# A change to a kernel

A Trainium2 kernel in raw Bass. Each change is traced through the code before it is run; then its result is given, and at the end why.

## The inputs

From the reference program:

~~~python
kernel_name = 'mk_dlrm_tower_d1_rec_r8_524a89'
~~~

The reference program's inputs, by name, type and shape:

~~~text
dense_ctx: float32 [512, 16]
ids: int32 [512, 39]
tbl_0: float32 [1250, 16]
tbl_1: float32 [1250, 16]
tbl_2: float32 [125000, 16]
tbl_3: float32 [1250, 16]
tbl_4: float32 [1250, 16]
tbl_5: float32 [125000, 16]
tbl_6: float32 [125000, 16]
tbl_7: float32 [12500, 16]
tbl_8: float32 [125000, 16]
tbl_9: float32 [1000, 16]
tbl_10: float32 [1000, 16]
tbl_11: float32 [125000, 16]
tbl_12: float32 [1000, 16]
tbl_13: float32 [1250, 16]
tbl_14: float32 [1000, 16]
tbl_15: float32 [12500, 16]
tbl_16: float32 [1250, 16]
tbl_17: float32 [125000, 16]
tbl_18: float32 [1000, 16]
tbl_19: float32 [12500, 16]
tbl_20: float32 [12500, 16]
tbl_21: float32 [12500, 16]
tbl_22: float32 [1000, 16]
tbl_23: float32 [12500, 16]
tbl_24: float32 [12500, 16]
tbl_25: float32 [1000, 16]
tbl_26: float32 [12500, 16]
tbl_27: float32 [1000, 16]
tbl_28: float32 [125000, 16]
tbl_29: float32 [1000, 16]
tbl_30: float32 [1000, 16]
tbl_31: float32 [1250, 16]
tbl_32: float32 [1000, 16]
tbl_33: float32 [1250, 16]
tbl_34: float32 [12500, 16]
tbl_35: float32 [1250, 16]
tbl_36: float32 [1250, 16]
tbl_37: float32 [1000, 16]
tbl_38: float32 [12500, 16]
W_top1: float32 [400, 512]
b_top1: float32 [512]
W_top2: float32 [512, 256]
b_top2: float32 [256]
W_top3: float32 [256, 1]
L0_rec_w0: float32 [1521, 128]
L0_rec_w1: float32 [4992, 128]
L0_rec_w2: float32 [4992, 128]
L0_rec_b0: float32 [128]
L0_rec_b1: float32 [128]
L0_rec_b2: float32 [128]
~~~

## The kernel

This version passes the check below. Parts that the changes do not touch are left out, as marked.

~~~python
import concourse.bass as bass
import numpy as np
from concourse import mybir
from contextlib import ExitStack
FIELDS = 39
EMB = 16
BATCH = 512
UNITS = 128
TOP1, TOP2 = 512, 256
CB = 32
CHUNKS = BATCH // CB
ROWS = CB * EMB
COLS = 128
TILES = ROWS // COLS
GATHERS = 10
SLOT_FIELDS = 128 // CB
LAST_SLOTS = FIELDS * CB - (GATHERS - 1) * 128
OFFSETS = (FIELDS + 1) // 2
PER_TILE = 128 // FIELDS
PAIR_OFFSETS = list(range(2, OFFSETS))
PAIR_TILES = len(PAIR_OFFSETS) // PER_TILE
PAIR_ROWS = PER_TILE * FIELDS
EXTRA = 128 - PAIR_ROWS
EXTRA_PAIRS = [(0, 0, 1, FIELDS - 1), (2, 2 * EXTRA, 2 * EXTRA + 1, 2 * EXTRA - 1)]
SQUARES = PAIR_TILES
PAIR_GROUPS = [[0, 1], [2, 3], [4, 5], [6]]
NP = len(PAIR_GROUPS)
DIRECT = 2
EXAMPLES = 128 // FIELDS
DIRECT_GATHERS = -(-CB // EXAMPLES)
BATCHES = [(0, 4), (4, 8), (8, DIRECT_GATHERS)]
NB = len(BATCHES)
PICKS = PAIR_TILES + 2
SCRATCH_FIELDS = FIELDS + 5 * SLOT_FIELDS
DMA_SCRATCH = 4096
def batch_columns(b):
    first, last = BATCHES[b]
    return slice(first * EXAMPLES * EMB, min(last * EXAMPLES * EMB, ROWS))
def tile_rows(tile):
    return 128 if tile <= EXTRA_PAIRS[-1][0] + 1 else PAIR_ROWS
PER_BANK = 4
A_BANKS = 5
BANKS = -(-FIELDS // PER_BANK)
D_BANKS = BANKS - A_BANKS
A_FIELDS = A_BANKS * PER_BANK - 1
D_FIELDS = FIELDS - A_FIELDS
ADDS = A_BANKS - 1
LEFT = (D_FIELDS - 3, D_FIELDS - 2)
TOTAL = (D_FIELDS - 4) % PER_BANK
MERGES = 3
A_RING, D_RING = 2, 3
SUMS = 5
LEAD = 7
PATTERN = ["D", "A"] * 5
JOBS = []
for _it in range(CHUNKS + 1):
    JOBS += [(1, _it, _q) for _q in range(TILES)] if _it < CHUNKS else []
    JOBS += [(2, _it - 1, _q) for _q in range(TILES)] if _it else []
NJ = len(JOBS)
JOB_AT = {j: n for n, j in enumerate(JOBS)}
def step_at(it, q):
    return JOB_AT[(1, it, q) if q < TILES else (2, it - 1, q - TILES)]
FINISHES = [(0, 0, None, None), (0, 1, (0, 3), (0, 16)), (1, 0, (step_at(1, 0), 3), (step_at(1, 1), 0))]
for _it in range(1, CHUNKS + 1):
    if _it >= 2:
        _q = 0 if _it < CHUNKS else TILES
        FINISHES.append((2, _it - 2, (step_at(_it, _q), 3), (step_at(_it, _q + 1), 3)))
    if _it < CHUNKS - 1:
        FINISHES.append((0, _it + 1, (step_at(_it, 3), 0), (step_at(_it, 3), 14)))
    if _it < CHUNKS:
        FINISHES.append((1, _it, (step_at(_it, 4), 3), (step_at(_it, 5), 3)))
FINISHES.append((2, CHUNKS - 1, None, None))
FINISH_NO = {(k, c): f for f, (k, c, _, _) in enumerate(FINISHES)}
NORMS = [([(0, 0)], None, None, None), ([(0, 1)], (1, 1), (1, 0), (1, 4)),
         ([(1, 0)], (step_at(1, 1), 3), (step_at(1, 1), 1), (step_at(1, 1), 9))]
for _it in range(1, CHUNKS + 1):
    if _it < CHUNKS - 1:
        NORMS.append(([(0, _it + 1)], (step_at(_it, 4), 1), (step_at(_it, 4), 0), (step_at(_it, 4), 6)))
    _items = [(1, _it)] if _it < CHUNKS else []
    _items += [(2, _it - 2)] if _it >= 2 else []
    NORMS.append((_items, (step_at(_it, 5), 7), (step_at(_it, 5), 3), (step_at(_it, 6), 2)))
NORMS.append(([(2, CHUNKS - 1)], None, None, None))
HALVES_AT = {}
for _b, (_items, _, _, _at) in enumerate(NORMS):
    for _k, _c in _items:
        if _at and _k < 2:
            if _c == (1 if _k == 0 else 0):
                HALVES_AT[_k + 1, _c] = (1, 3) if _k == 0 else (step_at(1, 1), 4)
            else:
                HALVES_AT[_k + 1, _c] = (step_at(_c - 1, 5), 0) if _k == 0 else (step_at(_c, 6), 1)
NORM_NO = {item: b for b, (items, _, _, _) in enumerate(NORMS) for item in items}
PAIRS_AT, SQUARES_AT, PAIR_MATMULS_AT = {}, {}, {}
for _c in range(1, CHUNKS):
    _it = _c - 1
    if _c < DIRECT:
        continue
    if _it == 1:
        _made = [(step_at(_it, 1), 6), (step_at(_it, 1), 12), (step_at(_it, 1), 17), (step_at(_it, 2), 5)]
        _summed = {(step_at(_it, 1), 5): [0], (step_at(_it, 1), 8): [1], (step_at(_it, 2), 0): [2],
                   (step_at(_it, 2), 2): [3], (step_at(_it, 2), 4): [4], (step_at(_it, 2), 6): [5],
                   (step_at(_it, 2), 8): [6]}
    else:
        _first = (step_at(_it, 0), 2) if _it == 2 else (step_at(_it - 1, 7), 12)
        _made = [_first, (step_at(_it, 0), 12), (step_at(_it, 1), 12), (step_at(_it, 2), 5)]
        _summed = {(step_at(_it, 0), 5): [0], (step_at(_it, 0), 8): [1], (step_at(_it, 1), 1): [2],
                   (step_at(_it, 1), 4): [3], (step_at(_it, 2), 1): [4], (step_at(_it, 2), 4): [5],
                   (step_at(_it, 2), 8): [6]}
    SQUARES_AT[step_at(_it, 1), 3] = _c
    PAIRS_AT.update({at: (_c, p) for p, at in enumerate(_made)})
    PAIR_MATMULS_AT.update({at: (_c, tiles) for at, tiles in _summed.items()})
TURNS_AT = {((0, 4) if _c == 1 else (step_at(_c - 1, 3), 2)): _c for _c in range(1, CHUNKS)}
TURN_COPIES_AT = {((0, 2) if _c == 1 else (step_at(_c - 1, 3), 1)): _c for _c in range(1, CHUNKS)}
W_LOADS = {1: [(0, 16), (16, 28), (28, 39)], 2: [(0, 14), (14, 27), (27, 39)]}
W_PIECES = {1: [(0, 16), (16, 28), (28, 39)], 2: [(0, 7), (7, 14), (14, 21), (21, 27), (27, 33), (33, 39)]}
GATHER_STEPS = [(0, 2), (1, 2), (2, 2), (3, 1)]
W2_HIGH_AT = {(0, 4): 0, (1, 1): 1, (1, 2): 2, (1, 3): 3, (2, 1): 4, (2, 2): 5}
W2_LOW_AT = {(1, 4): 0, (1, 14): 1, (2, 6): 2, (2, 14): 3, (3, 10): 4, (4, 8): 5}
LEAD_BATCHES = {1: 1, 4: 2}
CTX_ROWS = 2 * 32 + EMB
CTX_STEP = step_at(5, 0)
TOP_AT = {(NJ - 1, 2): 0, (NJ - 1, 4): 1, (NJ - 1, 6): 2}
FEATURE_AT = [0, BATCH, 2 * BATCH + CB]
def cin_kernel(nc, first_in, idx_in, base_in, table, ctx_t, w0a, w0b, w1, w2, b0, b1, b2,
               w_top1, b_top1, w_top2, b_top2, w_top3, out):
    f32, f32r, i32 = mybir.dt.float32, mybir.dt.float32r, mybir.dt.int32
    ALU, ACT, AX = mybir.AluOpType, mybir.ActivationFunctionType, mybir.AxisListType
    F32_MAX = float(np.finfo(np.float32).max)
    scratch = nc.dram_tensor("x_scratch", [CHUNKS, SCRATCH_FIELDS * CB, EMB], f32, kind="Internal").ap()
    with ExitStack() as ctx:
        def sb(name, shape, dt=f32):
            return ctx.enter_context(nc.sbuf_tensor(name, shape, dt))
        def pb(name):
            return ctx.enter_context(nc.psum_tensor(name, [128, 512], f32))
        def sem(name):
            return ctx.enter_context(nc.semaphore(name))
        first_sb = sb("first_sb", [128, DIRECT * DIRECT_GATHERS + 1], i32)
        first_idx = sb("first_idx", [128, DIRECT * DIRECT_GATHERS], i32)
        ids_sb = sb("ids_sb", [128, CHUNKS * GATHERS], i32)
        base_sb = sb("base_sb", [128, GATHERS], i32)
        idx = sb("idx", [128, 2, GATHERS], i32)
        gathered = sb("gathered", [128, 2, GATHERS, EMB])
        x_pairs = sb("x_pairs", [128, PAIR_TILES + 2, ROWS])
        x_rot = x_pairs[:, 0:PAIR_TILES, :]
        x_reps = [x_pairs[:, PAIR_TILES + i, :] for i in range(2)]
        x_rep = x_reps[0]
        z0 = sb("z0", [128, PAIR_TILES + 1, ROWS])
        w0_sb = sb("w0_sb", [128, PAIR_TILES + 1, UNITS])
        z0s = sb("z0s", [PAIR_ROWS, ROWS], f32r)
        w0s = sb("w0s", [PAIR_ROWS, UNITS], f32r)
        low_rows = sb("low_rows", [128, 2])
        ones = sb("ones", [128, 128])
        identity = sb("identity", [128, 128])
        w_raw = {k: sb(f"w{k}_raw", [128, FIELDS, UNITS]) for k in (1, 2)}
        w_hi = {k: sb(f"w{k}_hi", [128, FIELDS, UNITS], f32r) for k in (1, 2)}
        w_lo = {k: sb(f"w{k}_lo", [128, FIELDS, UNITS], f32r) for k in (1, 2)}
        t = sb("t", [128, 3, ROWS])
        squares = sb("squares", [128, ROWS])
        dsum = sb("dsum", [128, 3, CB])
        ssq = sb("ssq", [128, 3, CB])
        root = sb("root", [128, 3, CB])
        r_first = sb("r_first", [128, 3, CB])
        h = sb("h", [128, FEATURE_AT[2] + BATCH])
        prev = sb("prev", [128, 2, ROWS])
        prev_hi = {k: sb(f"prev{k}_hi", [128, 2, ROWS], f32r) for k in (1, 2)}
        prev_lo = {k: sb(f"prev{k}_lo", [128, 2, ROWS], f32r) for k in (1, 2)}
        x_col = sb("x_col", [128, 3, TILES, FIELDS + 1])
        sums = sb("sums", [128, SUMS, PER_BANK, UNITS])
        scaled = sb("scaled", [128, A_BANKS - 1, PER_BANK, UNITS])
        example_of = sb("example_of", [128, EXAMPLES])
        twice = scaled[0:PAIR_ROWS, 3, 2, 0:2 * FIELDS]
        turns = sums[0:PAIR_ROWS, 3:5, :, :].rearrange("p n i u -> p (n i) u")
        direct = t[0:PAIR_ROWS, 1:3, :].rearrange("p k r -> p (k r)")[:, 0:DIRECT * DIRECT_GATHERS * EMB]
        direct = direct.rearrange("p (c s e) -> p c s e", c=DIRECT, e=EMB)
        apart = h[0:PAIR_ROWS, FEATURE_AT[1]:FEATURE_AT[1] + DIRECT * DIRECT_GATHERS * EXAMPLES * EMB]
        apart = apart.rearrange("p (c s b e) -> p c s b e", c=DIRECT, b=EXAMPLES, e=EMB)
        w0b_sb = scaled[:, 2:4, :, :].rearrange("p a i u -> p (a i) u")[:, 0:PAIR_TILES, :]
        bias = sb("bias", [128, 3])
        top1c_sb = sb("top1c_sb", [CTX_ROWS, TOP1], f32r)
        ctx_sb = sb("ctx_sb", [CTX_ROWS, BATCH], f32r)
# ... lines 180 to 182 left out
        btop2_sb = sb("btop2_sb", [128, TOP2 // 128])
        top1_sb = w_raw[1][:, 0:12, :].rearrange("p (k a) u -> p k (a u)", k=3)
        top1c_raw = w_raw[1][0:CTX_ROWS, 12:16, :].rearrange("p a u -> p (a u)")
        ctx_raw = w_raw[1][0:CTX_ROWS, 16:20, :].rearrange("p a u -> p (a u)")
        top2_sb = w_raw[1][:, 20:28, :].rearrange("p (k a) u -> p k (a u)", k=TOP1 // 128)
        h1 = w_raw[2][:, 0:16, :].rearrange("p (k a) u -> p k (a u)", k=TOP1 // 128)
        y_sb = w_raw[2][0:1, 24:28, :].rearrange("p a u -> p (a u)")
        h2 = w_raw[2][:, 16:24, :].rearrange("p (k a) u -> p k (a u)", k=TOP2 // 128)
        bank_a = [pb(f"bank_a{n}") for n in range(A_RING)]
        bank_d = [pb(f"bank_d{n}") for n in range(D_RING)]
        acc0 = pb("acc0")
        turned = pb("turned")
        small = pb("small")
        norm2 = small[:, 0:3 * CB]
        x_turned = small[:, 3 * CB:3 * CB + TILES * (FIELDS + 1)]
        r = small[:, 256:256 + 3 * CB].rearrange("p (k b) -> p k b", b=CB)
        first_loaded = sem("first_loaded")
        first_made = sem("first_made")
# ... lines 201 to 228 left out
        x_turn_done = sem("x_turn_done")
        x_col_made = sem("x_col_made")
# ... lines 231 to 261 left out
        PAIR_LOADS = [2 * PER_TILE + 3, 2 * PER_TILE + 3, PER_TILE, 0]
        R_STEPS = 4
        TOP_LOADS = 2 * 3 + 2
        def a_fields_of(a):
            return min(PER_BANK, A_FIELDS - a * PER_BANK)
        def d_fields_of(d):
            return min(PER_BANK, D_FIELDS - d * PER_BANK)
        def d_count(n, d):
            return n * D_FIELDS + min(PER_BANK * (d + 1), D_FIELDS)
        def gathered_by(c):
            return 16 * GATHERS * ((c - DIRECT) // 2 + 1)
        def multiplied_by(c, b, tile):
            return (c * NB + b) * (PAIR_TILES + 1) + tile + 1
        def squares_by(c, b=NB - 1):
            return c * NB + b + 1 if c < DIRECT else DIRECT * NB + c - DIRECT + 1
        def pairs_by(c):
            if c < DIRECT:
                return multiplied, multiplied_by(c, NB - 1, SQUARES)
            return pairs_made, (c - DIRECT + 1) * NP
        def pick_banks(c):
            return [bank_a[0], bank_a[1]] * (c == 0) + [bank_d[0], bank_d[1], bank_d[2], turned]
        def pick_bank(c, b, item):
            banks = pick_banks(c)
            return banks[(b * PICKS + item) % len(banks)]
        def pick_taken(c, b, item):
            if item < 2:
                return reps_made, (c * NB + b) * 2 + item + 1
            return multiplied, multiplied_by(c, b, item - 2)
        def x_of(c, q, m):
            return x_col[:, c % 3, q, m:m + 1]
        def load_rows(queue, c, p, to, first, dims):
            rows = scratch[c, :, :].rearrange("(m b) e -> m (b e)", b=CB)
            at = rows[first:first + 1, :]
            queue.dma_start(to, bass.AP(at.tensor, at.offset, dims + [[1, ROWS]])).then_inc(pairs_loaded[p], 16)
        def load_reps(queue, c, p):
            for kk in range(PER_TILE):
                load_rows(queue, c, p, x_reps[p][kk * FIELDS:(kk + 1) * FIELDS, :], 0, [[ROWS, FIELDS]])
            load_rows(queue, c, p, x_reps[p][PAIR_ROWS:128, :], EXTRA_PAIRS[p][1], [[2 * ROWS, EXTRA]])
        def load_partners(queue, c, p):
            tiles = PAIR_GROUPS[p]
            for kk in range(PER_TILE):
                load_rows(queue, c, p, x_rot[kk * FIELDS:(kk + 1) * FIELDS, tiles[0]:tiles[0] + len(tiles), :],
                          PAIR_OFFSETS[PER_TILE * tiles[0] + kk], [[ROWS, FIELDS], [PER_TILE * ROWS, len(tiles)]])
            if p < 2:
                tile, _, *partners = EXTRA_PAIRS[p]
                for i, partner in enumerate(partners):
                    load_rows(queue, c, p, x_rot[PAIR_ROWS:128, tile + i, :], partner, [[2 * ROWS, EXTRA]])
        def pairs_landed(c, p):
            return 16 * (c - DIRECT + 1) * PAIR_LOADS[p]
        raws = {1: w1, 2: w2}
        def load_raw(queue, k, part):
            lo, hi = W_LOADS[k][part]
            queue.dma_start(w_raw[k][:, lo:hi, :], raws[k][:, lo:hi, :]).then_inc(w_loaded[k][part], 16)
        def bdim(ap):
            return ap.rearrange("p (b e) -> p b e", e=EMB)
        def feature_columns(items):
            k, c = items[0]
            first = h[:, FEATURE_AT[k] + c * CB:FEATURE_AT[k] + (c + 1) * CB]
            ats = [FEATURE_AT[k] + c * CB for k, c in items]
            steps = {b - a for a, b in zip(ats, ats[1:])} or {CB}
            assert len(steps) == 1
            return bass.AP(first.tensor, first.offset, [first.ap[0], [steps.pop(), len(items)], [1, CB]])
        block = ctx.enter_context(nc.Block())
        @block.gpsimd
        def _(pool):
            def make_rows(c):
                nc.gpsimd.tensor_tensor(out=idx[:, c % 2, :], in0=ids_sb[:, c * GATHERS:(c + 1) * GATHERS],
                                        in1=base_sb[:, :], op=ALU.add).then_inc(idx_made, 1)
            def start_chunk(c):
                if c >= DIRECT + 2:
                    pool.wait_ge(scratch_stored, (c - DIRECT - 1) * 48)
                pool.wait_ge(idx_made, c - DIRECT + 1)
            def gather_direct(c, s):
                b = [first <= s < last for first, last in BATCHES].index(True)
                at = c * DIRECT_GATHERS + s
                nc.gpsimd.indirect_dma_start(
                    out=direct[:, c, s, :], out_offset=None, in_=table[:, :],
                    in_offset=bass.IndirectOffsetOnAxis(ap=first_idx[0:PAIR_ROWS, at:at + 1], axis=0)
                ).then_inc(direct_gathered[c][b], 16)
            def gather(c, j):
                n = 128 if j < GATHERS - 1 else LAST_SLOTS
                nc.gpsimd.indirect_dma_start(
                    out=gathered[0:n, c % 2, j, :], out_offset=None, in_=table[:, :],
                    in_offset=bass.IndirectOffsetOnAxis(ap=idx[0:n, c % 2, j:j + 1], axis=0)
                ).then_inc(gather_done[c % 2], 16)
                if j == GATHERS // 2 and DIRECT < c < CHUNKS - 1:
                    pool.wait_ge(gather_done[(c - 1) % 2], gathered_by(c - 1))
                    make_rows(c + 1)
            def add_bank(at):
                n, a = divmod(at, A_BANKS)
                if n >= NJ or a == 0:
                    return
                pool.wait_ge(a_scaled, at + 1)
                if a > 1:
                    pool.wait_ge(a_added, ADDS * n + a - 1)
                w = a_fields_of(a)
                nc.gpsimd.tensor_tensor(out=sums[:, n % SUMS, 0:w, :], in0=sums[:, n % SUMS, 0:w, :],
                                        in1=scaled[:, a - 1, 0:w, :], op=ALU.add).then_inc(a_added, 1)
            def low(k, c):
                pool.wait_ge(prev_hi_made[k], c + 1)
                nc.gpsimd.tensor_tensor(out=prev_lo[k][:, c % 2, :], in0=prev[:, k - 1, :],
                                        in1=prev_hi[k][:, c % 2, :].bitcast(f32),
                                        op=ALU.subtract).then_inc(prev_lo_made[k], 1)
            nc.gpsimd.memset(ones[:, :], 1.0).then_inc(ones_made, 1)
            pool.wait_ge(ones_made, 1)
            nc.gpsimd.affine_select(out=identity[:, :], in_=ones[:, :], pattern=[[-1, 128]], base=0,
                                    channel_multiplier=1, compare_op=ALU.is_equal,
                                    fill=0.0).then_inc(identity_made, 1)
# ... lines 370 to 411 left out
            def store_chunk(c):
                g = gathered[:, c % 2, :, :]
                dst = scratch[c, :, :]
                full = (GATHERS - 1) * 128
                sp.wait_ge(gather_done[c % 2], gathered_by(c))
                sp.dma_start(dst[0:full, :].rearrange("(j p) e -> p j e", p=128),
                             g[:, 0:GATHERS - 1, :]).then_inc(scratch_stored, 16)
                sp.dma_start(dst[full:full + LAST_SLOTS, :].rearrange("(j p) e -> p j e", p=LAST_SLOTS),
                             g[0:LAST_SLOTS, GATHERS - 1:GATHERS, :]).then_inc(scratch_stored, 16)
                sp.dma_start(dst[FIELDS * CB:SCRATCH_FIELDS * CB, :].rearrange("(j p) e -> p j e", p=128),
                             g[:, 0:5, :]).then_inc(scratch_stored, 16)
# ... lines 423 to 454 left out
        def _(act):
            def split_high(k, piece):
                lo, hi = W_PIECES[k][piece]
                part = [first <= lo < last for first, last in W_LOADS[k]].index(True)
                act.wait_ge(w_loaded[k][part], 16)
                nc.scalar.activation(w_hi[k][:, lo:hi, :], w_raw[k][:, lo:hi, :], ACT.Copy).then_inc(w_hi_made[k], 1)
            def scale_bank(at):
                n, a = divmod(at, A_BANKS)
                if n >= NJ:
                    return
                k, c, q = JOBS[n]
                act.wait_ge(a_ready, at + 1)
                if a == 0:
                    if n >= SUMS:
                        act.wait_ge(turn_done, n - SUMS + 1)
                    to = sums[:, n % SUMS, :, :]
                else:
                    if n >= 1:
                        act.wait_ge(a_added, ADDS * (n - 1) + a)
                    to = scaled[:, a - 1, :, :]
                for i in range(a_fields_of(a)):
                    op = nc.scalar.activation(to[:, i, :], bank_a[at % A_RING][:, i * UNITS:(i + 1) * UNITS], ACT.Copy,
                                              scale=x_of(c, q, a * PER_BANK + i))
                op.then_inc(a_scaled, 1)
            def copy_x(c):
                act.wait_ge(x_turn_done, c + 1)
                if c >= 3:
                    act.wait_ge(d_added, d_count(JOB_AT[2, c - 3, TILES - 1], D_BANKS - 1))
                nc.scalar.activation(x_col[:, c % 3, :, :], x_turned.rearrange("p (q m) -> p q m", m=FIELDS + 1),
                                     ACT.Copy).then_inc(x_col_made, 1)
            def make_reps(c, b):
                columns = batch_columns(b)
                for item in range(2):
                    act.wait_ge(picked, (c * NB + b) * PICKS + item + 1)
                    if c:
                        act.wait_ge(*pairs_by(c - 1))
                        act.wait_ge(x_turn_done, c)
                    nc.scalar.activation(x_reps[item][:, columns], pick_bank(c, b, item)[:, columns],
                                         ACT.Copy).then_inc(reps_made, 1)
            def square_x(c, b=None):
                columns = slice(0, ROWS) if b is None else batch_columns(b)
                count = squares_by(c) if b is None else squares_by(c, b)
                if b is None:
                    act.wait_ge(pairs_loaded[0], pairs_landed(c, 0))
                else:
                    act.wait_ge(reps_made, (c * NB + b) * 2 + 1)
                if c:
                    act.wait_ge(*pairs_by(c - 1))
                    act.wait_ge(pairs_summed, c)
                nc.scalar.activation(z0[0:PAIR_ROWS, SQUARES, columns], x_rep[0:PAIR_ROWS, columns],
                                     ACT.Square).then_inc(x_squared, 1)
                act.wait_ge(x_squared, count)
                nc.scalar.activation(z0s[:, columns], z0[0:PAIR_ROWS, SQUARES, columns],
                                     ACT.Copy).then_inc(squares_hi_made, 1)
            def finish(k, c):
                f = FINISH_NO[k, c]
                if k == 0:
                    act.wait_ge(pairs_summed, c + 1)
                else:
                    act.wait_ge(turn_done, JOB_AT[k, c, TILES - 1] + 1)
                ps = acc0 if k == 0 else turned
                if c:
                    if k < 2:
                        act.wait_ge(prev_made[k + 1], c)
                    else:
                        act.wait_ge(values_summed, FINISH_NO[k, c - 1] + 1)
                nc.scalar.activation(t[:, k, :], ps[:, :], ACT.Identity, bias=bias[:, k:k + 1]).then_inc(biased, 1)
                if f:
                    act.wait_ge(squares_summed, f)
                nc.scalar.activation(squares[:, :], ps[:, :], ACT.Square, bias=bias[:, k:k + 1]).then_inc(squared, 1)
            def roots(b):
                ks = [k for k, _ in NORMS[b][0]]
                act.wait_ge(norm_done, b + 1)
                if b:
                    act.wait_ge(r_step, b * R_STEPS)
                nc.scalar.activation(root[:, ks[0]:ks[-1] + 1, :],
                                     norm2[:, ks[0] * CB:(ks[-1] + 1) * CB].rearrange("p (k b) -> p k b", b=CB),
                                     ACT.Sqrt).then_inc(root_done, 1)
            def high(k, c):
                act.wait_ge(prev_made[k], c + 1)
                nc.scalar.activation(prev_hi[k][:, c % 2, :], prev[:, k - 1, :],
                                     ACT.Copy).then_inc(prev_hi_made[k], 1)
            act.dma_start(w0_sb[:, :, :], w0a).then_inc(w0_loaded, 16)
            act.dma_start(w0b_sb[:, :, :], w0b).then_inc(w0_loaded, 16)
            for k, b in enumerate((b0, b1, b2)):
                act.dma_start(bias[:, k:k + 1], b).then_inc(bias_loaded, 16)
            act.wait_ge(ids_loaded, 32)
            for part in range(len(W_LOADS[1])):
                load_raw(act, 1, part)
            act.dma_start(top3_sb[:, :], w_top3).then_inc(top_bias_loaded, 16)
            act.dma_start(btop1_sb[:, :], b_top1).then_inc(top_bias_loaded, 16)
            act.dma_start(btop2_sb[:, :], b_top2).then_inc(top_bias_loaded, 16)
            act.wait_ge(w0_loaded, 32)
            nc.scalar.activation(w0s[:, :], w0_sb[0:PAIR_ROWS, SQUARES, :], ACT.Copy).then_inc(w0s_hi_made, 1)
            for b in range(NB):
                split_high(1, b)
                make_reps(0, b)
                square_x(0, b)
            act.wait_ge(bias_loaded, 48)
            copy_x(0)
            finish(0, 0)
            make_reps(1, 0)
            square_x(1, 0)
            roots(0)
            high(1, 0)
            for at in range(LEAD):
                scale_bank(at)
                if at in LEAD_BATCHES:
                    make_reps(1, LEAD_BATCHES[at])
                    square_x(1, LEAD_BATCHES[at])
            for n in range(NJ):
                for a in range(A_BANKS):
                    scale_bank(A_BANKS * n + LEAD + a)
                    if (n, a) in W2_HIGH_AT:
                        split_high(2, W2_HIGH_AT[n, a])
                    if (n, a) in TURN_COPIES_AT:
                        copy_x(TURN_COPIES_AT[n, a])
                    if (n, a) in SQUARES_AT:
                        square_x(SQUARES_AT[n, a])
                    if (n, a) == (CTX_STEP, 1):
                        act.wait_ge(top_loaded, TOP_LOADS * 16)
                        nc.scalar.activation(ctx_sb[:, :], ctx_raw, ACT.Copy).then_inc(ctx_hi_made, 1)
                    if (n, a) == (CTX_STEP, 2):
                        nc.scalar.activation(top1c_sb[:, :], top1c_raw, ACT.Copy).then_inc(ctx_hi_made, 1)
                    for b, (_, _, at, _) in enumerate(NORMS):
                        if at == (n, a):
                            roots(b)
                    for k, c, at, _ in FINISHES:
                        if at == (n, a):
                            finish(k, c)
                    for item, at in HALVES_AT.items():
                        if at == (n, a):
                            high(*item)
            finish(2, CHUNKS - 1)
            roots(len(NORMS) - 1)
            act.wait_ge(top_bias_loaded, 3 * 16)
            tops = [acc0, bank_a[0], bank_a[1], bank_d[0]]
            for n in range(TOP1 // 128):
                act.wait_ge(h1_ps, n + 1)
                nc.scalar.activation(h1[:, n, :], tops[n][:, :], ACT.Relu,
                                     bias=btop1_sb[:, n:n + 1]).then_inc(h1_done, 1)
            for n in range(TOP2 // 128):
                act.wait_ge(h2_ps, n + 1)
                nc.scalar.activation(h2[:, n, :], bank_d[1 + n][:, :], ACT.Relu,
                                     bias=btop2_sb[:, n:n + 1]).then_inc(h2_done, 1)
            act.wait_ge(y_ps, 1)
            nc.scalar.copy(y_sb[:, :], turned[0:1, :]).then_inc(y_done, 1)
        @block.tensor
        def _(pe):
            def three_terms(bank, k, c, q, m, count):
                at = slice(q * COLS, (q + 1) * COLS)
                lo, hi = prev_lo[k][:, c % 2, at], prev_hi[k][:, c % 2, at]
                to = bank[:, 0:count * UNITS]
                w_h = w_hi[k][:, m:m + count, :].rearrange("p m u -> p (m u)")
                w_l = w_lo[k][:, m:m + count, :].rearrange("p m u -> p (m u)")
                nc.tensor.matmul(to, lo, w_h, start=True, stop=False)
                nc.tensor.matmul(to, hi, w_l, start=False, stop=False)
                return nc.tensor.matmul(to, hi, w_h, start=False, stop=True)
            def bank_for_act(at):
                n, a = divmod(at, A_BANKS)
                if n >= NJ:
                    return
                k, c, q = JOBS[n]
                if n == 0:
                    m = a * PER_BANK
                    pe.wait_ge(w_lo_made[1], 1 + sum(m >= lo for lo, _ in W_PIECES[1][1:]))
                if (k, c, q) == (2, 0, 0) and a == 0:
                    pe.wait_ge(w_lo_made[2], len(W_PIECES[2]))
                if q == 0 and a == 0:
                    pe.wait_ge(prev_lo_made[k], c + 1)
                if at >= A_RING:
                    pe.wait_ge(a_scaled, at - A_RING + 1)
                three_terms(bank_a[at % A_RING], k, c, q, a * PER_BANK, a_fields_of(a)).then_inc(a_ready, 1)
            def bank_for_dve(n, d):
                k, c, q = JOBS[n]
# ... lines 630 to 640 left out
            def turn_sums(n):
                k, c, q = JOBS[n]
                pe.wait_ge(merged, MERGES * (n + 1))
                if q == 0 and n >= TILES:
                    k, c, _ = JOBS[n - 1]
                    pe.wait_ge(squared, FINISH_NO[k, c] + 1)
                nc.tensor.transpose(turned[:, q * COLS:(q + 1) * COLS], sums[:, n % SUMS, TOTAL, :],
                                    identity[:, :]).then_inc(turn_done, 1)
            def turn_x(c):
                if c < DIRECT:
                    pe.wait_ge(reps_made, (c * NB + NB - 1) * 2 + 1)
                else:
                    pe.wait_ge(pairs_loaded[0], pairs_landed(c, 0))
                if c:
                    pe.wait_ge(x_col_made, c)
                if begun["norms"]:
                    pe.wait_ge(h_ready, begun["norms"])
                begun["turns"] += 1
                for q in range(TILES):
                    op = nc.tensor.transpose(x_turned[:, q * (FIELDS + 1):(q + 1) * (FIELDS + 1)],
                                             x_rep[0:FIELDS + 1, q * COLS:(q + 1) * COLS],
                                             identity[0:FIELDS + 1, 0:FIELDS + 1])
                op.then_inc(x_turn_done, 1)
            def pair_matmul(c, tile, b=None):
                columns = slice(0, ROWS) if b is None else batch_columns(b)
                group = [p for p in range(NP) if tile in PAIR_GROUPS[p]][0]
                if tile == 0 and c:
                    pe.wait_ge(squared, FINISH_NO[0, c - 1] + 1)
                if b is not None:
                    pe.wait_ge(multiplied, multiplied_by(c, b, tile))
                elif tile == PAIR_GROUPS[group][0]:
                    pe.wait_ge(pairs_made, (c - DIRECT) * NP + group + 1)
                rows = tile_rows(tile)
                if tile == SQUARES:
                    op = nc.tensor.matmul(acc0[:, columns], w0s[:, :], z0s[:, columns], start=False, stop=True)
                    if b in (None, NB - 1):
                        op.then_inc(pairs_summed, 1)
                else:
                    nc.tensor.matmul(acc0[:, columns], w0_sb[0:rows, tile, :], z0[0:rows, tile, columns],
                                     start=(tile == 0), stop=False)
            def norms(b):
                items = NORMS[b][0]
                ks = [k for k, _ in items]
                pe.wait_ge(squares_summed, max(FINISH_NO[item] for item in items) + 1)
                if b:
                    pe.wait_ge(h_ready, b)
                pe.wait_ge(x_col_made, begun["turns"])
                begun["norms"] += 1
                nc.tensor.matmul(norm2[:, ks[0] * CB:(ks[-1] + 1) * CB], ones[:, :],
                                 ssq[:, ks[0]:ks[-1] + 1, :].rearrange("p k b -> p (k b)"),
                                 start=True, stop=True).then_inc(norm_done, 1)
            def pick(c, b):
                columns = batch_columns(b)
                x = apart[:, c, :, :, :].rearrange("p s b e -> p (s b e)")
                pe.wait_ge(set_apart, c * NB + b + 1)
                for item in range(PICKS):
                    since = b * PICKS + item - len(pick_banks(c))
                    if since >= 0:
                        pe.wait_ge(*pick_taken(c, since // PICKS, since % PICKS))
                    rows = 128 if item < 2 else tile_rows(item - 2)
                    nc.tensor.matmul(pick_bank(c, b, item)[0:rows, columns], turns[:, item, 0:rows], x[:, columns],
                                     start=True, stop=True).then_inc(picked, 1)
            def sum_pairs(c, b):
                for tile in range(PAIR_TILES + 1):
                    pair_matmul(c, tile, b)
            def keep_busy(count):
                for _ in range(count):
                    nc.tensor.matmul(small[:, :], ones[:, :], w_raw[1][:, 0:4, :].rearrange("p m u -> p (m u)"),
                                     start=True, stop=True)
            begun = {"turns": 0, "norms": 0}
            pe.wait_ge(identity_made, 1)
            pe.wait_ge(w_loaded[1][0], 16)
            keep_busy(3)
            pe.wait_ge(turns_made, 2 * PICKS - 2)
            pick(0, 0)
            pe.wait_ge(w0_folded, 1)
            pe.wait_ge(w0s_made, 1)
            sum_pairs(0, 0)
            pick(0, 1)
            sum_pairs(0, 1)
            pick(0, 2)
            turn_x(0)
            sum_pairs(0, 2)
            pick(1, 0)
            norms(0)
            sum_pairs(1, 0)
            for at in range(LEAD):
                bank_for_act(at)
                if at in LEAD_BATCHES:
                    pick(1, LEAD_BATCHES[at])
                    sum_pairs(1, LEAD_BATCHES[at])
            N1, N2 = TOP1 // 128, TOP2 // 128
            tops = [acc0, bank_a[0], bank_a[1], bank_d[0]]
            feats = [(top1c_sb, ctx_sb[:, :])] + \
                    [(top1_sb[:, k, :], h[:, FEATURE_AT[k]:FEATURE_AT[k] + BATCH]) for k in range(3)]
            def top1(n, k):
                w, x = feats[k]
                return nc.tensor.matmul(tops[n][:, :], w[:, n * 128:(n + 1) * 128], x, start=(k == 0), stop=(k == 3))
            for n in range(NJ):
                d = a = 0
                for place, whose in enumerate(PATTERN):
                    if whose == "D":
                        bank_for_dve(n, d)
                        d += 1
                    else:
                        bank_for_act(A_BANKS * n + LEAD + a)
                        a += 1
                    if place == 5 and n:
                        turn_sums(n - 1)
                    if (n, place) in TOP_AT:
                        pe.wait_ge(top_loaded, TOP_LOADS * 16)
                        pe.wait_ge(ctx_made, 2)
                        pe.wait_ge(h_ready, len(NORMS) - 2)
                        pe.wait_ge(squared, FINISH_NO[0, CHUNKS - 1] + 1)
                        top1(0, TOP_AT[n, place])
                    if (n, place) in TURNS_AT:
                        turn_x(TURNS_AT[n, place])
                    if (n, place) in PAIR_MATMULS_AT:
                        c, tiles = PAIR_MATMULS_AT[n, place]
                        for tile in tiles:
                            pair_matmul(c, tile)
                    for b, (_, at, _, _) in enumerate(NORMS):
                        if at == (n, place):
                            norms(b)
            pe.wait_ge(a_scaled, A_BANKS * NJ)
            for k in range(3):
                top1(1, k)
            turn_sums(NJ - 1)
            for k in range(3):
                top1(2, k)
            norms(len(NORMS) - 1)
            pe.wait_ge(d_added, NJ * D_FIELDS)
            for k in range(3):
                top1(3, k)
            pe.wait_ge(h_ready, len(NORMS))
            for n in range(N1):
                top1(n, 3).then_inc(h1_ps, 1)
            pe.wait_ge(top_bias_loaded, 3 * 16)
            for k in range(N1):
                pe.wait_ge(h1_done, k + 1)
                for n in range(N2):
                    mm = nc.tensor.matmul(bank_d[1 + n][:, :], top2_sb[:, k, n * 128:(n + 1) * 128], h1[:, k, :],
                                          start=(k == 0), stop=(k == N1 - 1))
                    if k == N1 - 1:
                        mm.then_inc(h2_ps, 1)
            for k in range(N2):
                pe.wait_ge(h2_done, k + 1)
                mm = nc.tensor.matmul(turned[0:1, :], top3_sb[:, k:k + 1], h2[:, k, :],
                                      start=(k == 0), stop=(k == N2 - 1))
            mm.then_inc(y_ps, 1)
        @block.vector
        def _(dve):
            def split_low(k, piece):
                lo, hi = W_PIECES[k][piece]
                dve.wait_ge(w_hi_made[k], piece + 1)
                nc.vector.tensor_tensor(out=w_lo[k][:, lo:hi, :], in0=w_raw[k][:, lo:hi, :],
                                        in1=w_hi[k][:, lo:hi, :].bitcast(f32),
                                        op=ALU.subtract).then_inc(w_lo_made[k], 1)
            def low_squares(c, b=None):
                columns = slice(0, ROWS) if b is None else batch_columns(b)
                dve.wait_ge(squares_hi_made, squares_by(c) if b is None else squares_by(c, b))
                return nc.vector.scalar_tensor_tensor(
                    out=z0s[:, columns], in0=z0s[:, columns].bitcast(f32), scalar=low_rows[0:PAIR_ROWS, 0:1],
                    in1=z0[0:PAIR_ROWS, SQUARES, columns], op0=ALU.mult, op1=ALU.add)
            def apart_batch(c, b):
                first, last = BATCHES[b]
                dve.wait_ge(direct_gathered[c][b], 16 * (last - first))
                if c == 0 and b == 0:
                    dve.wait_ge(example_made, 1)
                shape = [PAIR_ROWS, last - first, EXAMPLES, EMB]
                nc.vector.tensor_tensor(out=apart[:, c, first:last, :, :],
                                        in0=direct[:, c, first:last, :].unsqueeze(2).to_broadcast(shape),
                                        in1=example_of[0:PAIR_ROWS, :].unsqueeze(1).unsqueeze(3).to_broadcast(shape),
                                        op=ALU.mult).then_inc(set_apart, 1)
            def multiply_batch(c, b):
                columns = batch_columns(b)
                if c:
                    dve.wait_ge(pairs_summed, c)
                for tile in range(PAIR_TILES):
                    dve.wait_ge(picked, (c * NB + b) * PICKS + tile + 3)
                    if tile % 2 == 0 and tile < 4:
                        dve.wait_ge(reps_made, (c * NB + b) * 2 + tile // 2 + 1)
                    rows = tile_rows(tile)
                    nc.vector.tensor_tensor(out=z0[0:rows, tile, columns],
                                            in0=pick_bank(c, b, tile + 2)[0:rows, columns],
                                            in1=x_reps[min(tile // 2, 1)][0:rows, columns],
                                            op=ALU.mult).then_inc(multiplied, 1)
                low_squares(c, b).then_inc(multiplied, 1)
# ... lines 829 to 842 left out
            def taken(n, u):
                d, i = divmod(u, PER_BANK)
                return bank_d[(D_BANKS * n + d) % D_RING][:, i * UNITS:(i + 1) * UNITS]
# ... lines 846 to 875 left out
            def sum_values(k, c):
                dve.wait_ge(biased, FINISH_NO[k, c] + 1)
                nc.vector.tensor_reduce(dsum[:, k, :], bdim(t[:, k, :]), AX.X, ALU.add).then_inc(values_summed, 1)
            def sum_squares(k, c):
                dve.wait_ge(squared, FINISH_NO[k, c] + 1)
                nc.vector.tensor_reduce(ssq[:, k, :], bdim(squares[:, :]), AX.X, ALU.add).then_inc(squares_summed, 1)
            def span_of(b):
                ks = [k for k, _ in NORMS[b][0]]
                return slice(ks[0], ks[-1] + 1)
            def reciprocal_step(b, step):
                s = span_of(b)
                if step == 0:
                    dve.wait_ge(root_done, b + 1)
                    nc.vector.reciprocal(r_first[:, s, :], root[:, s, :]).then_inc(r_step, 1)
                    return
                dve.wait_ge(r_step, b * R_STEPS + step)
                if step == 1:
                    sq = norm2[:, s.start * CB:s.stop * CB].rearrange("p (k b) -> p k b", b=CB)
                    nc.vector.scalar_tensor_tensor(out=r[:, s, :], in0=sq, scalar=F32_MAX, in1=r_first[:, s, :],
                                                   op0=ALU.min, op1=ALU.mult).then_inc(r_step, 1)
                if step == 2:
                    nc.vector.scalar_tensor_tensor(out=r[:, s, :], in0=r[:, s, :], scalar=-0.5, in1=r_first[:, s, :],
                                                   op0=ALU.mult, op1=ALU.mult).then_inc(r_step, 1)
                if step == 3:
                    nc.vector.scalar_tensor_tensor(out=r[:, s, :], in0=r[:, s, :], scalar=1.5, in1=r_first[:, s, :],
                                                   op0=ALU.add, op1=ALU.mult).then_inc(r_step, 1)
            def features(b):
                s = span_of(b)
                dve.wait_ge(r_step, (b + 1) * R_STEPS)
                dve.wait_ge(values_summed, max(FINISH_NO[item] for item in NORMS[b][0]) + 1)
                nc.vector.tensor_tensor(out=feature_columns(NORMS[b][0]), in0=r[:, s, :], in1=dsum[:, s, :],
                                        op=ALU.mult).then_inc(h_ready, 1)
            def make_prev(b, k, c):
                dve.wait_ge(r_step, (b + 1) * R_STEPS)
                if c:
                    dve.wait_ge(prev_lo_made[k], c)
                if c >= 2:
                    dve.wait_ge(d_ready, D_BANKS * (JOB_AT[k, c - 2, TILES - 1] + 1))
                nc.vector.tensor_tensor(out=bdim(prev[:, k - 1, :]), in0=bdim(t[:, k - 1, :]),
                                        in1=r[:, k - 1, :].unsqueeze(2).to_broadcast([128, CB, EMB]),
                                        op=ALU.mult).then_inc(prev_made[k], 1)
            nc.vector.memset(lows_of[:, :], 0.0).then_inc(lows_of_made, 1)
            dve.wait_ge(lows_of_made, 1)
            nc.vector.memset(lows_of[64:96, 0:1], -1.0).then_inc(lows_of_made, 1)
            nc.vector.memset(lows_of[32:64, 1:2], -1.0).then_inc(lows_of_made, 1)
            dve.wait_ge(identity_made, 1)
            nc.vector.tensor_reduce(example_of[0:PAIR_ROWS, :],
                                    identity[0:PAIR_ROWS, 0:PAIR_ROWS].rearrange("p (b m) -> p b m", m=FIELDS),
                                    AX.X, ALU.add).then_inc(example_made, 1)
            nc.vector.tensor_tensor(out=twice[:, 0:FIELDS], in0=identity[0:PAIR_ROWS, 0:FIELDS],
                                    in1=identity[0:PAIR_ROWS, FIELDS:2 * FIELDS], op=ALU.add).then_inc(twice_made, 1)
            dve.wait_ge(twice_made, 1)
            for half in (1, 0):
                nc.vector.tensor_tensor(out=twice[:, half * FIELDS:(half + 1) * FIELDS], in0=twice[:, 0:FIELDS],
                                        in1=identity[0:PAIR_ROWS, 2 * FIELDS:3 * FIELDS],
                                        op=ALU.add).then_inc(twice_made, 1)
                dve.wait_ge(twice_made, 3 - half)
            def turned_by(first, dims):
                at = twice[:, first:]
                return bass.AP(at.tensor, at.offset, [at.ap[0]] + dims)
            for item in range(PICKS):
                first, step = (0, 0) if item < 2 else (PAIR_OFFSETS[PER_TILE * (item - 2)], 1)
                nc.vector.tensor_copy(turns[:, item, 0:PAIR_ROWS].rearrange("p (k m) -> p k m", m=FIELDS),
                                      turned_by(first, [[step, PER_TILE], [1, FIELDS]])).then_inc(turns_made, 1)
            for p, (tile, fields, *partners) in enumerate(EXTRA_PAIRS):
                for item, first in [(p, fields)] + [(2 + tile + i, partner) for i, partner in enumerate(partners)]:
                    nc.vector.tensor_copy(turns[:, item, PAIR_ROWS:128],
                                          turned_by(first, [[2, EXTRA]])).then_inc(turns_made, 1)
            dve.wait_ge(w0_loaded, 32)
            nc.vector.tensor_tensor(out=w0_sb[:, 0:PAIR_TILES, :], in0=w0_sb[:, 0:PAIR_TILES, :],
                                    in1=w0b_sb[:, :, :], op=ALU.add).then_inc(w0_folded, 1)
            dve.wait_ge(w0s_hi_made, 1)
            dve.wait_ge(low_rows_set, 4)
            nc.vector.scalar_tensor_tensor(out=w0s[:, :], in0=w0s[:, :].bitcast(f32), scalar=low_rows[0:PAIR_ROWS, 1:2],
                                           in1=w0_sb[0:PAIR_ROWS, SQUARES, :], op0=ALU.mult,
                                           op1=ALU.add).then_inc(w0s_made, 1)
            for b in range(NB):
                apart_batch(0, b)
                multiply_batch(0, b)
            split_low(1, 0)
            apart_batch(1, 0)
            sum_values(0, 0)
            sum_squares(0, 0)
            multiply_batch(1, 0)
            for step in range(R_STEPS):
                reciprocal_step(0, step)
            make_prev(0, 1, 0)
            dve.wait_ge(prev_hi_made[1], 1)
            nc.vector.tensor_tensor(out=prev_lo[1][:, 0, :], in0=prev[:, 0, :], in1=prev_hi[1][:, 0, :].bitcast(f32),
                                    op=ALU.subtract).then_inc(prev_lo_made[1], 1)
            features(0)
            apart_batch(1, 1)
            split_low(1, 1)
            multiply_batch(1, 1)
            split_low(1, 2)
            apart_batch(1, 2)
            multiply_batch(1, 2)
            def clear_ctx():
                dve.wait_ge(w_lo_made[1], len(W_PIECES[1]))
                nc.vector.memset(w_raw[1][0:96, 12:20, :], 0.0).then_inc(ctx_cleared, 1)
            def split_ctx(at):
                dve.wait_ge(ctx_hi_made, at + 1)
                dve.wait_ge(lows_of_made, 3)
                out, raw = ((ctx_sb, ctx_raw), (top1c_sb, top1c_raw))[at]
                nc.vector.scalar_tensor_tensor(out=out[:, :], in0=out[:, :].bitcast(f32),
                                               scalar=lows_of[0:CTX_ROWS, at:at + 1], in1=raw,
                                               op0=ALU.mult, op1=ALU.add).then_inc(ctx_made, 1)
            for n in range(NJ):
                for u in range(D_FIELDS):
                    if (n, u) == (4, 0):
                        clear_ctx()
                    if n == CTX_STEP and u in (12, 16):
                        split_ctx((u - 12) // 4)
                    add_field(n, u)
                    if u == LEFT[1]:
                        merge(n, 0)
                        merge(n, 1)
                    if u == 0 and n:
                        merge(n - 1, 2)
                    for b, (items, _, _, at) in enumerate(NORMS):
                        if at and at[0] == n:
                            since = u - at[1]
                            if since in (0, 1, 2, 3):
                                reciprocal_step(b, since)
                            prevs = [(k + 1, c) for k, c in items if k < 2]
                            if since in (4, 5) and since - 4 < len(prevs):
                                make_prev(b, *prevs[since - 4])
                            if since == 6:
                                features(b)
                    for k, c, _, at in FINISHES:
                        if at == (n, u):
                            sum_values(k, c)
                        if at and at == (n, u - 3):
                            sum_squares(k, c)
                    if (n, u) in W2_LOW_AT:
                        split_low(2, W2_LOW_AT[n, u])
                    if (n, u) in PAIRS_AT:
                        make_pairs(*PAIRS_AT[n, u])
            merge(NJ - 1, 2)
            sum_values(2, CHUNKS - 1)
            sum_squares(2, CHUNKS - 1)
            for step in range(R_STEPS):
                reciprocal_step(len(NORMS) - 1, step)
            features(len(NORMS) - 1)
def kernel(**inputs):
    import concourse.bacc as bacc
    from concourse.bass_utils import run_bass_kernel_spmd
    def lay(a):
        return np.ascontiguousarray(a)
    tables = [np.asarray(inputs[f"tbl_{f}"]) for f in range(FIELDS)]
    starts = np.concatenate([[0], np.cumsum([a.shape[0] for a in tables])])[:FIELDS].astype(np.int32)
    slot_fields = GATHERS * SLOT_FIELDS
    def slots(a):
        a = a.reshape(CHUNKS, CB, FIELDS).transpose(0, 2, 1)
        a = np.concatenate([a, np.zeros((CHUNKS, slot_fields - FIELDS, CB), a.dtype)], axis=1)
        a = a.reshape(CHUNKS, GATHERS, SLOT_FIELDS * CB)
        return lay(a.transpose(2, 0, 1).reshape(128, CHUNKS * GATHERS))
    def direct_slots(ids, starts):
        a = ids[0:DIRECT * CB].reshape(DIRECT, CB, FIELDS)
        a = np.concatenate([a, np.zeros((DIRECT, DIRECT_GATHERS * EXAMPLES - CB, FIELDS), a.dtype)], axis=1)
        a = a.reshape(DIRECT * DIRECT_GATHERS, PAIR_ROWS).T
        return lay(np.concatenate([a, np.tile(starts, EXAMPLES)[:, None].astype(a.dtype)], axis=1))
# ... lines 1038 to 1057 left out
    def units_first(w):
        return lay(w.reshape(FIELDS, UNITS, UNITS).transpose(1, 0, 2))
# ... lines 1060 to 1079 left out
    args = [nc.dram_tensor(f"in_{name}", a.shape, mybir.dt.from_np(a.dtype), kind="ExternalInput").ap()
            for name, a in arrays.items()]
    args.append(nc.dram_tensor("scores", (1, BATCH), mybir.dt.float32, kind="ExternalOutput").ap())
# ... lines 1083 to 1086 left out
~~~

## The check

Each version is built for the chip and then run in the instruction-level simulator with its race detector on. The run must end, and the outputs must be finite and agree with the reference within bounds. A version can fail by a data race, a semaphore race, a deadlock, NaN or inf, wrong values, a read of memory that it has not written, or a refusal by the build. The simulator fills memory that was never written with NaN and refuses most reads of bytes that still belong to an earlier tile.

## Change 1, to the kernel above

~~~diff
--- before.py
+++ after.py
@@ -115,7 +115,8 @@
 GATHER_STEPS = [(0, 2), (1, 2), (2, 2), (3, 1)]
 W2_HIGH_AT = {(0, 4): 0, (1, 1): 1, (1, 2): 2, (1, 3): 3, (2, 1): 4, (2, 2): 5}
 W2_LOW_AT = {(1, 4): 0, (1, 14): 1, (2, 6): 2, (2, 14): 3, (3, 10): 4, (4, 8): 5}
-LEAD_BATCHES = {1: 1, 4: 2}
+LEAD_PICKS = {1: 1, 4: 2}
+LEAD_SUMS = {1: 0, 3: 1, 6: 2}
 CTX_ROWS = 2 * 32 + EMB
 CTX_STEP = step_at(5, 0)
 TOP_AT = {(NJ - 1, 2): 0, (NJ - 1, 4): 1, (NJ - 1, 6): 2}
@@ -553,15 +554,15 @@
             act.wait_ge(bias_loaded, 48)
             copy_x(0)
             finish(0, 0)
+            roots(0)
+            high(1, 0)
             make_reps(1, 0)
             square_x(1, 0)
-            roots(0)
-            high(1, 0)
             for at in range(LEAD):
                 scale_bank(at)
-                if at in LEAD_BATCHES:
-                    make_reps(1, LEAD_BATCHES[at])
-                    square_x(1, LEAD_BATCHES[at])
+                if at in LEAD_PICKS:
+                    make_reps(1, LEAD_PICKS[at])
+                    square_x(1, LEAD_PICKS[at])
             for n in range(NJ):
                 for a in range(A_BANKS):
                     scale_bank(A_BANKS * n + LEAD + a)
@@ -721,14 +722,15 @@
             pick(0, 2)
             turn_x(0)
             sum_pairs(0, 2)
+            keep_busy(2)
+            norms(0)
             pick(1, 0)
-            norms(0)
-            sum_pairs(1, 0)
             for at in range(LEAD):
                 bank_for_act(at)
-                if at in LEAD_BATCHES:
-                    pick(1, LEAD_BATCHES[at])
-                    sum_pairs(1, LEAD_BATCHES[at])
+                if at in LEAD_SUMS:
+                    sum_pairs(1, LEAD_SUMS[at])
+                if at in LEAD_PICKS:
+                    pick(1, LEAD_PICKS[at])
             N1, N2 = TOP1 // 128, TOP2 // 128
             tops = [acc0, bank_a[0], bank_a[1], bank_d[0]]
             feats = [(top1c_sb, ctx_sb[:, :])] + \
@@ -953,10 +955,9 @@
                 apart_batch(0, b)
                 multiply_batch(0, b)
             split_low(1, 0)
-            apart_batch(1, 0)
             sum_values(0, 0)
             sum_squares(0, 0)
-            multiply_batch(1, 0)
+            apart_batch(1, 0)
             for step in range(R_STEPS):
                 reciprocal_step(0, step)
             make_prev(0, 1, 0)
@@ -964,8 +965,9 @@
             nc.vector.tensor_tensor(out=prev_lo[1][:, 0, :], in0=prev[:, 0, :], in1=prev_hi[1][:, 0, :].bitcast(f32),
                                     op=ALU.subtract).then_inc(prev_lo_made[1], 1)
             features(0)
+            multiply_batch(1, 0)
+            split_low(1, 1)
             apart_batch(1, 1)
-            split_low(1, 1)
             multiply_batch(1, 1)
             split_low(1, 2)
             apart_batch(1, 2)
~~~

### Trace

1. The diff in order.
- Constants: `LEAD_BATCHES` becomes `LEAD_PICKS = {1: 1, 4: 2}` and `LEAD_SUMS = {1: 0, 3: 1, 6: 2}`.
- ACT prologue: `roots(0)` and `high(1, 0)` move before `make_reps(1, 0)` and `square_x(1, 0)`. This touches `root`, `prev_hi[1]`, `x_reps`, `z0`, `z0s`.
- ACT lead loop: renamed dict, same keys.
- PE prologue: `keep_busy(2)` is added after `sum_pairs(0, 2)`, `norms(0)` goes before `pick(1, 0)`, and `sum_pairs(1, 0)` leaves. This touches PSUM `small`, the pick banks and `acc0`.
- PE lead loop: sums at 1, 3, 6, before the picks at 1, 4.
- DVE: `apart_batch(1, 0)` goes after the two sums, `multiply_batch(1, 0)` after `features(0)`, and `split_low(1, 1)` before `apart_batch(1, 1)`.

2. Constants by hand. `PER_TILE` = 3, `OFFSETS` = 20, 18 pair offsets, `PAIR_TILES` = 6, `SQUARES` = 6, `PICKS` = 8, `NB` = 3. Banks for chunk 1 picks are `bank_d[0..2]` and `turned`, four in all. The dictionaries cover batch 0 (sum at 1), batch 1 (pick at 1, sum at 3) and batch 2 (pick at 4, sum at 6). `pick(1, 0)` stands before the loop, so each batch is picked and summed once, in batch order. No use of the name `LEAD_BATCHES` remains in the printed code.

3. ACT order: can `roots(0)` placed early block? It waits `norm_done` ≥ 1. That comes from `norms(0)` on PE, which waits `squares_summed` ≥ 1 and `x_col_made` ≥ 1. The first comes from DVE `sum_squares(0, 0)`, fed by ACT `finish(0, 0)`, and the second from ACT `copy_x(0)`. Both ACT calls precede `roots(0)`. PE reaches `norms(0)` before `pick(1, 0)`, so it needs no chunk 1 reps. `high(1, 0)` waits `prev_made[1]` ≥ 1, from `make_prev(0, 1, 0)`, which DVE reaches before `multiply_batch(1, 0)`. No cycle appears.

4. DVE order: `apart_batch(1, 0)` writes `apart[:, 1, 0:4]` inside `h` and reads `direct[:, 1]`, which lies in `t[:, 1:3]`. `features(0)` writes `h` columns 0 to 31, while `apart` begins at column 512. `finish(0, 0)` writes `t[:, 0]`. These are disjoint. `set_apart` still rises batch by batch, 4 for (1, 0), then 5, then 6, so the `pick` waits keep their meaning. `w_lo_made[1]` still rises in piece order.

5. PE lead loop, walked.
- `pick(1, 0)`: items 0 to 3 have `since` < 0. Items 4 and 5 wait `reps_made` 7 and 8, which ACT gives after `high(1, 0)`. Items 6 and 7 wait `multiplied` 22 and 23, which DVE gives after `features(0)`.
- at 0: `w_lo_made[1]` ≥ 1, `prev_lo_made[1]` ≥ 1, both earlier on DVE.
- at 1: bank 1, then `sum_pairs(1, 0)` waits `multiplied` 22 to 28. Its last value needs `squares_hi_made` 4 from `square_x(1, 0)`, before ACT's lead loop. Then `pick(1, 1)` has item 0 with `since` = 4, `multiplied` 24, already met, and later items need ACT's reps made at 1.
- at 3: `a_scaled` ≥ 1, then `sum_pairs(1, 1)` needs `square_x(1, 1)`, which follows `scale_bank(1)`.
- at 4: m = 16 needs `w_lo_made[1]` ≥ 2, given by `split_low(1, 1)`, and `a_scaled` ≥ 2. Then `pick(1, 2)`; ACT gets `a_ready` 5 first and makes the reps.
- at 6: `a_scaled` ≥ 4 is on ACT before its reps at 4. Then `sum_pairs(1, 2)`, after `split_low(1, 2)`, which waits only `w_hi_made[1]` ≥ 3.
No wait cycle is found in these trips.

6. `acc0`: does `sum_pairs(1, 0)` overwrite chunk 0 before its readers? Tile 0 waits `squared` ≥ `FINISH_NO[0, 0] + 1` = 1. The Square in `finish(0, 0)` is issued after the biased copy and itself gives `squared`. The Trainium skill's PSUM page says that a start clears accumulation bits over the bank, not data. Each batch's group closes with tile 6 before the next opens, also with sums moved to 1, 3 and 6, since the picks write other banks.

7. The new `keep_busy(2)`. Its body is `nc.tensor.matmul(small[:, :], ones[:, :], w_raw[1][:, 0:4, :]...)` with `start=True`, and it has no wait and no increment. It writes all 512 columns of `small`. Those columns are shared: `norm2` is 0:96, `x_turned` is `small[:, 96:96 + 4*40]` = 96:256, and `r` is 256:352. Are any of them live at this point?
   `norm2` and `r` are first produced by `norms(0)` and `reciprocal_step(0, 1)`, both later, so they hold nothing needed. `x_turned` was written by `turn_x(0)` just before `sum_pairs(0, 2)`. Its reader is ACT `copy_x(0)`: `act.wait_ge(x_turn_done, c + 1)`, then an activation from `x_turned` to `x_col[:, 0]`, incrementing `x_col_made`.

8. Does anything order that read before the two matmuls? The line that would is `pe.wait_ge(x_col_made, begun["turns"])` in `norms`, with value 1. It stands after `keep_busy(2)` in PE order. The PE waits before it are those of `sum_pairs(0, 2)`: `multiplied` 15 to 21. Value 21 comes from `low_squares(0, 2)`, which waits `squares_hi_made` ≥ 3, the last increment of `square_x(0, 2)`. On ACT, `copy_x(0)` comes after that call, and also after `act.wait_ge(bias_loaded, 48)`. The six multiplies need `reps_made` 5 and 6 and picks, all earlier too. No DVE wait up to there names `x_col_made`, `biased` or `squared`. So PE can reach `keep_busy(2)` with `copy_x(0)` unstarted or running.

9. Does the earlier `keep_busy(3)` show the same exposure? It runs before any `turn_x` and any norm, when `small` has no reader, so it is harmless. The new call differs: a pending read of columns 96:256 exists in the same bank on all four quadrants. The PSUM page of the Trainium skill states that a TensorE write and a ScalarE read of one bank and quadrant at once is a collision. Even without overlap in time, the write and read are ordered by nothing. If the matmuls land first, `x_col[:, 0]` receives column sums of `w_raw[1]`, finite and wrong, which then scale the chunk 0 terms.

10. Remaining: `keep_busy` reads `ones` and `w_raw[1]` fields 0 to 3, covered by `w_loaded[1][0]` and `identity_made` at the start of PE. `clear_ctx` rewrites fields 12 to 19 only, much later. `norms(0)` overwrites `norm2` on the same engine with a fresh start. `turn_x(1)` still waits `reps_made` ≥ 11 and `h_ready` ≥ 1.

11. Weighing: the reordering of picks, sums, roots and halves holds in the printed lines. The fault is the unguarded write of the whole `small` bank between `turn_x(0)` and the `x_col_made` wait. The missing order exists on every schedule, while wrong `x_col` values depend on timing. The race detector is expected to report PE's write against ACT's read of `x_turned` first.

Verdict before the run: it fails with a data race (chance of passing: 4 in 100).

### Result

The version failed with a data race.

~~~text
PsumBankConflict: PSUM bank conflict (core 0): PE WRITE(small) and the earlier Activation READ(small) both use PSUM bank 7, partitions 0-31, and nothing orders them: the earlier instruction is Activation instruction #28 and engine PE is only synchronized with Activation instructions through #27.
Prior Instruction I-2537 : ACT Activation wait:S[x_turn_done]>=1 out=[dt.float32@x_col_set:[[480, 128], [1, 160]]] in=[dt.float32@small_set+96:[[512, 128], [1, 160]], 0, 1, 0] func=ActivationFunctionType.Copy  update:S[x_col_made]++1
Current Instruction I-6943 :  PE Matmult out=[dt.float32@small_set:[[512, 128], [1, 512]]] in=[dt.float32@w1_raw_set:[[4992, 128], [1, 512]], dt.float32@ones_set:[[128, 128], [1, 128]]] start_tensor_calc=True stop_tensor_calc=True tile_size=(128, 128) tile_position=(0, 0) 
~~~

## Trying a fix

Steps 7 and 8 found this. The Activation read of `small` at +96, 160 columns, is `copy_x(0)`, instruction #28; the PE write of 512 columns is `keep_busy(2)`, ordered only through #27. The repair must put the `x_col_made` wait before that call.

~~~diff
--- before.py
+++ after.py
@@ -723,4 +723,5 @@
             turn_x(0)
             sum_pairs(0, 2)
+            pe.wait_ge(x_col_made, begun["turns"])
             keep_busy(2)
             norms(0)
~~~

`begun["turns"]` is 1 here, so the first matmul waits until `copy_x(0)` has read `x_turned`. That copy needs only `x_turn_done`, already issued by `turn_x(0)`, and loaded biases, so no cycle arises. Later readers of `small` follow `norm_done`, which comes after the matmuls on PE. `keep_busy(3)` precedes every reader. The remaining risk is a fault in the reordered picks or left-out lines; the waits walked again hold. Chance of passing: 91 in 100.

The patched version passed the check.

The pass confirms that the added wait orders `keep_busy(2)` after `copy_x(0)` in the simulator; the patched version was not run on a chip. It cures the fault and keeps the reordering, but gives up any overlap of the filler matmuls with that copy. "The repair must put" is too strong: a filler output in a bank with no pending readers would serve too.

## Why change 1 failed

The deciding rule comes from the PSUM page: two engines on one bank and quadrant must be ordered, whichever columns they use. Before the change, PE's next write to `small` after `turn_x(0)` was the matmul in `norms(0)`, behind its own `x_col_made` wait. By that page an overlap on a chip raises `PSUM_COLLISION` and can corrupt the read. A chip is open to this harm; whether the two overlap there was not tried.

The trace in hindsight. The verdict before the run was right, and step 8 decided it; the column ranges of step 7 hold as well. Recounting `reps_made` 7 and 8 and `multiplied` 22 to 28 in step 5, and `reps_made` 11 in step 10, gives the same values. Step 5 is false in its `a_scaled` counts: `A_RING` is 2, so `at - A_RING + 1` gives 2, 3 and 5 at 3, 4 and 6, not 1, 2 and 4. ACT gives the fifth in `scale_bank(4)`, still before its reps at 4, so the finding of no cycle stands. The pass of the patched version, which adds one wait before the filler, answers the questions of steps 3 to 6 about the reordered picks, sums and halves, for the simulator.

To carry over. When a filler matmul is called at a new place, list every live or still unread column of the PSUM bank it overwrites. Then check that a wait before the call, not one after it, covers each read or write of ScalarE or VectorE still pending in that bank and the quadrants that the matmul writes, whichever columns it touches.
